# A change to a kernel

A Trainium2 kernel in raw Bass. Each change is traced through the code before it is run; then its result is given, and at the end why.

## The inputs

The reference program's inputs, by name, type and shape:

~~~text
L0_attn_x: float32 [4, 512, 256]
L0_attn_wq: float32 [256, 256]
L0_attn_wk: float32 [64, 256]
L0_attn_wv: float32 [64, 256]
L0_attn_wo: float32 [256, 256]
L0_ffn_SU_ug: float32 [256]
L0_ffn_SU_dp: float32 [1024]
L0_ffn_Wscale_ug: float32 [2048]
L0_ffn_Wscale_dp: float32 [256]
L0_ffn_W_up: float32 [1024, 256]
L0_ffn_W_gate: float32 [1024, 256]
L0_ffn_W_down: float32 [256, 1024]
L1_attn_weight_qkv: float32 [768, 256]
L1_attn_weight_out: float32 [256, 256]
L1_ffn_gate_weight: float32 [64, 256]
L1_ffn_e_score_correction_bias: float32 [64]
L1_ffn_gate_proj: float32 [64, 176, 256]
L1_ffn_up_proj: float32 [64, 176, 256]
L1_ffn_down_proj: float32 [64, 256, 176]
~~~

## The kernel

This version passes the check below. Parts that the changes do not touch are left out, as marked.

~~~python
import numpy as np
from contextlib import ExitStack
import concourse.bass as bass
from concourse import mybir
F32 = mybir.dt.float32
BF16 = mybir.dt.bfloat16
FP16 = mybir.dt.float16
U32 = mybir.dt.uint32
I32 = mybir.dt.int32
ALU = mybir.AluOpType
ACT = mybir.ActivationFunctionType
AX = mybir.AxisListType
P = 128
B, T, D = 4, 512, 256
TOK = B * T
NT = TOK // P
TPB = T // P
KD = D // P
# ... lines 19 to 33 left out
NE, TOPK, NG, TOPG = 64, 8, 8, 4
EPG = NE // NG
INTER1 = 176
HI1 = INTER1 // 2
RSCALE = 2.5
NBLK = (TOK * TOPK + NE * P) // P
BPN = 48
# ... lines 41 to 51 stand in the diff
def sbuf(ctx, nc, name, shape, dt=F32):
    return ctx.enter_context(nc.sbuf_tensor(name, shape, dt))
def psum(ctx, nc, name, shape, dt=F32):
    return ctx.enter_context(nc.psum_tensor(name, shape, dt))
def sems(ctx, nc, *names):
    return [ctx.enter_context(nc.semaphore(n)) for n in names]
def prime(eng, *semaphores):
    for s in semaphores:
        eng.sem_inc(s, 1)
def apart(eng, sem):
    eng.sem_inc(sem, 1)
class Chain:
    def __init__(self, eng, sem):
        self.eng, self.sem, self.base, self.n = eng, sem, 0, 0
    def did(self, ins):
        ins.then_inc(self.sem, 1)
        self.n += 1
    def last(self):
        self.eng.wait_ge(self.sem, self.base + self.n)
    def step(self, ins):
        self.did(ins)
        self.last()
    def enter(self, i, per):
        self.start = self.n
        self.base = i * per
    def leave(self, count, per):
        assert self.n - self.start == per, (self.n - self.start, per)
        self.base, self.n = 0, self.start + count * per
def layer0_dense(nc, t, x_sb, v_pad):
    ctx = ExitStack()
    with ctx:
        ident = sbuf(ctx, nc, "a_ident", [P, P])
# ... lines 84 to 111 left out
        sg = sbuf(ctx, nc, "a_sg", [P, 2, T])
        hT = sbuf(ctx, nc, "a_hT", [P, NI0, T])
        ps_gu = psum(ctx, nc, "a_ps_gu", [P, 4, 512])
# ... lines 115 to 117 left out
        (const_in, had_in, wgu_in, wd_in, wqkv_in, scale_in, dve_step, pool_step, had_ready, had_copied,
         down_had, down_copied, var_ready, std_ready, xn_ready, xT_ready, xT_copied,
         qkv_ready, qkv_copied, parts_ready, partsT_ready, partsT_copied, stored, gu_ready,
         silu_ready, h_ready, down_ready, added, w_ready, v_clear) = sems(
# ... lines 122 to 126 left out
        x_in = sems(ctx, nc, *(f"a_x_in{b}" for b in range(B)))
        block = ctx.enter_context(nc.Block())
        @block.sync
        def _(sp):
            prime(sp, stored)
            sp.dma_start(had[:, :, :], t["had"]).then_inc(had_in, 16)
            for m, name in enumerate(("w_gateT", "w_upT")):
                sp.dma_start(w_raw[:, :, m, :],
                             t[name].rearrange("(k p) i -> p k i", p=P)).then_inc(wgu_in, 16)
            sp.dma_start(wd_raw[:, :, :], t["w_downT"].rearrange("(j p) d -> p j d", p=P))\
              .then_inc(wd_in, 16)
            with sp.Fori(0, B) as n:
                sp.wait_ge(partsT_copied, 1 + (n + 1) * TPB)
                sp.dma_start(t["qk_parts"][bass.ds(n, 1)].rearrange("b m p s -> p (b m) s"),
                             stage[:, :, :]).then_inc(stored, 16)
            sp.wait_ge(stored, 1 + B * 16)
        @block.gpsimd
        def _(pool):
            pool.memset(v_pad[:, :, :, :], 0.0).then_inc(v_clear, 1)
            pool.wait_ge(v_clear, 1)
            pool.memset(v_pad[:, :, :, HD:HD + 1], 1.0).then_inc(v_clear, 1)
            ch = Chain(pool, pool_step)
            pool.wait_ge(down_copied, 1)
            src, dst = wd_a, wd_b
            for h in (1, 2, 4):
                a = src[:, :, :].rearrange("p (u r h) d -> p u r (h d)", r=2, h=h)
                o = dst[:, :, :].rearrange("p (u r h) d -> p u r (h d)", r=2, h=h)
                ch.did(nc.gpsimd.tensor_tensor(o[:, :, 0, :], a[:, :, 0, :], a[:, :, 1, :], ALU.add))
                ch.step(nc.gpsimd.tensor_tensor(o[:, :, 1, :], a[:, :, 0, :], a[:, :, 1, :], ALU.subtract))
                src, dst = dst, src
            pool.wait_ge(scale_in, 64)
            for j in range(NI0):
                ch.did(nc.gpsimd.tensor_scalar(dst[:, j, :], src[:, j, :], su_dp[:, j:j + 1], None,
                                               ALU.mult))
            ch.last()
            scale = ws_dp[:, :].rearrange("p (a d) -> p a d", a=1).to_broadcast([P, NI0, D])
            nc.gpsimd.tensor_tensor(w_down[:, :, :], dst[:, :, :], scale, ALU.mult).then_inc(w_ready, 1)
        @block.scalar
        def _(act):
# ... lines 166 to 173 left out
            for b in range(B):
                act.dma_start(x_sb[:, TPB * b:TPB * (b + 1), :],
                              t["x"][T * b:T * (b + 1), :].rearrange("(i p) d -> p i d", p=P))\
                   .then_inc(x_in[b], 16)
            act.dma_start(ident[:, :], t["ident"]).then_inc(const_in, 16)
# ... lines 179 to 184 left out
            for m in range(KD):
                for w in range(2):
                    for c in range(2):
                        s = (m * 2 + w) * 2 + c
                        act.wait_ge(had_ready, s + 1)
                        nc.scalar.activation(w_gu[:, m, w, c * 512:(c + 1) * 512], ps_gu[:, s % 4, :],
                                             ACT.Copy, scale=su_ug[:, m:m + 1]).then_inc(had_copied, 1)
# ... lines 192 to 194 left out
            nc.scalar.activation(wd_a[:, :, :].rearrange("p (c a) d -> p c (a d)", c=4),
                                 ps_gu[:, :, :], ACT.Copy).then_inc(down_copied, 1)
            act.wait_ge(v_clear, 2)
            with act.Fori(0, B) as n:
                act.wait_ge(gu_ready, 1 + n * NI0)
                for i in range(TPB):
                    act.wait_ge(xT_ready, 1 + n * TPB + i + 1)
                    nc.scalar.activation(xnT[:, :, i * P:(i + 1) * P],
                                         ps_x[:, i % 2, 0:D].rearrange("p (k c) -> p k c", k=KD),
                                         ACT.Copy).then_inc(xT_copied, 1)
# ... lines 205 to 216 left out
                for i in range(NI0):
# ... lines 218 to 222 left out
                    nc.scalar.activation(sg[:, i % 2, :], ps_gu[:, 2 * (i % 2), :], ACT.Silu,
                                         scale=ws_ug[:, 1, i:i + 1]).then_inc(silu_ready, 1)
# ... lines 225 to 229 left out
        def _(dve):
# ... lines 231 to 244 left out
            PER = TPB * 10
            with dve.Fori(0, B) as n:
# ... lines 247 to 284 left out
                def gate(i):
                    dve.wait_ge(silu_ready, n * NI0 + i + 1)
                    if i == 0:
                        dve.wait_ge(down_ready, 1 + n * TPB)
                    nc.vector.scalar_tensor_tensor(hT[:, i, :], ps_gu[:, 2 * (i % 2) + 1, :],
                                                   ws_ug[:, 0, i:i + 1], sg[:, i % 2, :],
                                                   ALU.mult, ALU.mult).then_inc(h_ready, 1)
# ... lines 292 to 306 left out
        def _(pe):
# ... lines 308 to 381 left out
def layer0_attention(nc, t, v_pad, yn):
    ctx = ExitStack()
    with ctx:
        ident = sbuf(ctx, nc, "b_ident", [P, P])
# ... lines 386 to 401 left out
        ps_y = psum(ctx, nc, "b_ps_y", [P, 512])
# ... lines 403 to 410 left out
        block = ctx.enter_context(nc.Block())
# ... lines 412 to 416 left out
        def _(sp):
            sp.dma_start(mask[:, :], t["mask"]).then_inc(mask_in, 16)
            def load_k(b):
# ... lines 420 to 423 left out
                for i in range(NP_):
                    for j in range(NP_):
                        r = (i * NP_ + j) * HD
                        slot, row = ((6, 0), (7, 0), (7, 64))[j]
# ... lines 428 to 466 left out
        def _(act):
            prime(act, exp_done, y_copied)
            for b in range(B):
                with act.Fori(0, REP) as h:
                    hi = h + b * REP
                    def copy_y(G):
                        act.wait_ge(pv_done, 1 + hi * 2 + G + 1)
                        act.wait_ge(yT_ready, 1 + hi * 2)
                        nc.scalar.activation(y_raw[:, G, :], ps_y[:, :], ACT.Copy).then_inc(y_copied, 1)
                    act.wait_ge(pv_done, 1 + hi * 2)
                    for g in range(HKV):
                        gi = hi * HKV + g
                        for u in range(3):
                            act.wait_ge(st_ready, gi * 3 + u + 1)
                            n = UCOL[u + 1] - UCOL[u]
                            nc.scalar.activation(probs[:, g, UCOL[u]:UCOL[u + 1]], ps_e[:, u, 0:n],
                                                 ACT.Exp, scale=SCALE0).then_inc(exp_done, 1)
                        if g == 6:
                            copy_y(0)
                    copy_y(1)
        @block.vector
        def _(dve):
# ... lines 489 to 552 left out
        def _(pe):
            prime(pe, pv_done, yT_ready)
            for ph in range(B + 1):
# ... lines 556 to 630 left out
                if ph < B:
# ... lines 632 to 636 left out
                    nc.tensor.transpose(ps_t[:, 0, :], rowmax[:, :, :, :].rearrange("p g r a -> p (g r a)"),
                                        ident[:, :]).then_inc(mT_ready, 1)
def layer1_front(nc, t, x_sb, yn, qkv1, logits):
    ctx = ExitStack()
    with ctx:
        ident = sbuf(ctx, nc, "c_ident", [P, P])
# ... lines 643 to 648 left out
        xT = sbuf(ctx, nc, "c_xT", [P, 2, KD, P])
# ... lines 650 to 656 left out
        ps_xT = psum(ctx, nc, "c_ps_xT", [P, 512])
        ps_r = psum(ctx, nc, "c_ps_r", [P, 512])
        ps_qkv = psum(ctx, nc, "c_ps_qkv", [P, 2, 2, 512])
        (w_in, step, y_ready, yT_ready, yT_copied, o_ready, var_ready, std_ready, xn_ready,
         xn_stored, xT_ready, xT_copied, r_ready, r_copied, qkv_ready, qkv_copied, waits) = sems(
            ctx, nc, *("c_" + s for s in (
                "w_in step y_ready yT_ready yT_copied o_ready var_ready std_ready xn_ready "
                "xn_stored xT_ready xT_copied r_ready r_copied qkv_ready qkv_copied waits").split()))
        block = ctx.enter_context(nc.Block())
# ... lines 666 to 674 left out
        def _(sp):
            prime(sp, xn_stored)
            sp.dma_start(ident[:, :], t["ident"]).then_inc(w_in, 16)
            for w, name in ((w_o, "woT"), (w_r, "routerT"), (w_qkv, "w_qkv1T")):
                sp.dma_start(w[:, :, :], t[name].rearrange("(k p) i -> p k i", p=P)).then_inc(w_in, 16)
            def store(n, r, more):
                sp.wait_ge(xn_ready, n + 1)
                sp.dma_start(t["rows"][0:TOK].rearrange("(n p) d -> n p d", p=P)[bass.ds(n, 1), :, 0:D]
                             .rearrange("a p d -> p (a d)"), xn[:, r, :])\
                  .then_inc(xn_stored, 16)
            tiles(sp, store)
            sp.wait_ge(xn_stored, 1 + NT * 16)
        @block.gpsimd
        def _(pool):
            def copy(n, r, more):
                pool.wait_ge(yT_ready, 1 + (n + (r - 1) if r else n))
                nc.gpsimd.tensor_copy(y_cur[:, r, :], tile_of(yn, n)).then_inc(y_ready, 1)
            tiles(pool, copy)
        @block.scalar
        def _(act):
            prime(act, yT_copied, xT_copied, r_copied, qkv_copied)
            def copy_yT(n, r):
                act.wait_ge(yT_ready, 1 + n + 1)
                nc.scalar.activation(yT[:, r], ps_yT[:, 0:D].rearrange("p (k c) -> p k c", k=KD),
                                     ACT.Copy).then_inc(yT_copied, 1)
# ... lines 700 to 705 left out
            def tile(n, r, more):
                act.wait_ge(xT_ready, 1 + n + 1)
                nc.scalar.activation(xT[:, r], ps_xT[:, 0:D].rearrange("p (k c) -> p k c", k=KD),
                                     ACT.Copy).then_inc(xT_copied, 1)
# ... lines 710 to 714 left out
                nc.scalar.activation(tile_of(logits, n), ps_r[:, 0:NE], ACT.Copy).then_inc(r_copied, 1)
                act.wait_ge(qkv_ready, n + 1)
                nc.scalar.activation(tile_of(qkv1, n).rearrange("p (a c) -> p a c", a=2),
                                     ps_qkv[:, r, :, 0:384], ACT.Copy).then_inc(qkv_copied, 1)
            tiles(act, tile)
        @block.vector
        def _(dve):
            prime(dve, var_ready)
            ch = Chain(dve, step)
            def tile(n, r):
                dve.wait_ge(o_ready, n + 1)
                x = tile_of(x_sb, n)
                ch.step(nc.vector.tensor_tensor(x, x, ps_o[:, 0:D], ALU.add))
                apart(dve, waits)
                ch.step(nc.vector.bn_stats(stats[:, :], x))
                apart(dve, waits)
                ch.step(nc.vector.bn_aggr(mv[:, :], stats[:, :]))
                nc.vector.tensor_scalar(var[:, :], mv[:, 1:2], EPS, None, ALU.add).then_inc(var_ready, 1)
                dve.wait_ge(std_ready, n + 1)
                ch.step(nc.vector.reciprocal(rstd[:, :], std[:, :]))
                dve.wait_ge(xT_ready, 1 + (n - 1 if r else n))
                dve.wait_ge(xn_stored, 1 + ((n - 1 if r else n) * 16))
                nc.vector.tensor_scalar(xn[:, r, :], x, mv[:, 0:1], rstd[:, :],
                                        ALU.subtract, ALU.mult).then_inc(xn_ready, 1)
# ... lines 739 to 744 left out
        def _(pe):
            prime(pe, yT_ready, xT_ready)
            pe.wait_ge(w_in, 64)
            def transpose_y(n, r):
                pe.wait_ge(y_ready, n + 1)
                pe.wait_ge(yT_copied, 1 + n)
# ... lines 751 to 754 left out
            def output(n, r):
                pe.wait_ge(yT_copied, 1 + n + 1)
# ... lines 757 to 760 left out
                ins.then_inc(o_ready, 1)
# ... lines 762 to 764 left out
            def tile(n, r, more):
# ... lines 766 to 768 left out
                pe.wait_ge(xT_copied, 1 + n)
# ... lines 770 to 772 left out
                ins.then_inc(xT_ready, 1)
                if more == 2:
                    transpose_y(n + 2, r)
                pe.wait_ge(xT_copied, 1 + n + 1)
# ... lines 777 to 782 left out
                for c in range(2):
                    for k in range(KD):
                        ins = nc.tensor.matmul(ps_qkv[:, r, c, 0:384], xT[:, r, k, :],
                                               w_qkv[:, k, c * 384:(c + 1) * 384],
# ... lines 787 to 793 stand in the diff
        sums = sbuf(ctx, nc, "d_sums", [P, 2, P], BF16)
        order = sbuf(ctx, nc, "d_order", [P, 2, NG, NG])
        bias = sbuf(ctx, nc, "d_bias", [P, NE])
        tok_id = sbuf(ctx, nc, "d_tok_id", [P, NT])
# ... lines 798 to 808 stand in the diff
        tb = sbuf(ctx, nc, "d_tb", [P, NT * NE])
        hi = sbuf(ctx, nc, "d_hi", [P, NT * NG, 4])
        lo = sbuf(ctx, nc, "d_lo", [P, NT * NG, 4])
# ... lines 812 to 822 left out
        pos = sbuf(ctx, nc, "d_pos", [P, 2, NT * 8])
# ... lines 824 to 826 left out
        oh_b = sbuf(ctx, nc, "d_oh_b", [P, NOH, NLOAD], FP16)
        ps_cum = psum(ctx, nc, "d_ps_cum", [P, 2, 512])
        ps_tot = psum(ctx, nc, "d_ps_tot", [P, 512])
        ps_inv = psum(ctx, nc, "d_ps_inv", [P, 512])
        (bias_in, const_in, step, sig_done, sel_ready, cum_ready, pos_ready, oh_ready, oh_ready_pool, oh_used, be_ready, be_out,
         be_in, w_ready, w_out, zeroed, cleared) = sems(
            ctx, nc, *("d_" + s for s in (
# ... lines 834 to 846 stand in the diff
            sp.dma_start(sums[:, :, :], t["sums"]).then_inc(const_in, 16)
            sp.dma_start(order[:, :, :, :].rearrange("p a g h -> p (a g h)"),
                         t["order"].partition_broadcast(P)).then_inc(const_in, 16)
            sp.dma_start(tok_id[:, :], t["tok_id"]).then_inc(const_in, 16)
            sp.dma_start(iota[:, :], t["iota"].partition_broadcast(P)).then_inc(const_in, 16)
# ... lines 852 to 861 stand in the diff
            sp.wait_ge(be_ready, 1)
            sp.dma_start(t["blocks"].rearrange("(c p) -> p c", p=P), be_i[:, :],
# ... lines 864 to 867 left out
            sp.dma_start(block_expert[:, :], t["blocks"].rearrange("(a c) -> a c", a=1))\
              .then_inc(be_in, 16)
# ... lines 870 to 876 stand in the diff
            pool.wait_ge(const_in, 6 * 16)
            pool.wait_ge(pos_ready, 1)
            for j in range(POOL - 1, NT * 8, POOL):
                one_hots(pool, nc.gpsimd, j, oh_ready_pool)
        @block.scalar
        def _(act):
            nc.scalar.activation(sc[:, :, :], logits[:, :, :], ACT.Sigmoid).then_inc(sig_done, 1)
        @block.vector
        def _(dve):
            ch = Chain(dve, step)
            V = nc.vector
            def tt(out, a, b, op):
                ch.step(V.tensor_tensor(out, a, b, op))
# ... lines 890 to 916 left out
            for x, y in ((ta, 0), (tb, 1)):
                x4 = x[:, :].rearrange("p (n g) -> p n g", g=NG * NG)
# ... lines 919 to 938 left out
            tt(w[:, :, :], sc[:, :, :], sel[:, :, :], ALU.mult)
            ch.step(V.tensor_reduce(wsum[:, :], w[:, :, :], AX.X, ALU.add))
            ch.step(V.tensor_scalar(wsum[:, :], wsum[:, :], 1e-20, None, ALU.add))
            ch.step(V.reciprocal(wsum[:, :], wsum[:, :]))
            ch.step(V.tensor_scalar(wsum[:, :], wsum[:, :], RSCALE, None, ALU.mult))
            V.tensor_tensor(w[:, :, :], w[:, :, :],
                            wsum[:, :].rearrange("p (n a) -> p n a", a=1).to_broadcast([P, NT, NE]),
                            ALU.mult).then_inc(w_ready, 1)
            dve.wait_ge(cum_ready, 1)
            ch.step(V.tensor_scalar(nb[:, 0, :], ps_tot[:, 0:NE], (P - 1) / 2, 1.0 / P, ALU.add, ALU.mult))
            ch.step(V.tensor_scalar(nb[:, 0, :], nb[:, 0, :], 2.0 ** 23, None, ALU.add))
            ch.step(V.tensor_scalar(nb[:, 0, :], nb[:, 0, :], -2.0 ** 23, 1.0, ALU.add, ALU.max))
            src = 0
            for k in range(6):
                a, b = nb[:, src, :], nb[:, 1 + k % 2, :]
                ch.did(V.tensor_copy(b[:, 0:1 << k], a[:, 0:1 << k]))
# ... lines 955 to 974 left out
            ch.did(V.tensor_scalar(pos_i[:, 0, :], slot_i[:, :], P - 1, None, ALU.bitwise_and))
            ch.step(V.tensor_scalar(pos_i[:, 1, :], slot_i[:, :], 7, None, ALU.logical_shift_right))
            V.tensor_copy(pos[:, :, :], pos_i[:, :, :]).then_inc(pos_ready, 1)
            dve.wait_ge(pos_ready, 1)
            for j in range(NT * 8):
# ... lines 980 to 989 stand in the diff
            pe.wait_ge(sel_ready, 1)
            half = NT // 2
            for a in range(2):
                nc.tensor.matmul(ps_cum[:, a, :], sums[:, 0, :],
                                 selb[:, a * half:(a + 1) * half, :].rearrange("p n e -> p (n e)"),
                                 start=True, stop=False, skip_group_check=True)
                last = (a + 1) * half - 1
# ... lines 997 to 1007 left out
            for j in range(NT * 8):
                if j % POOL == POOL - 1:
                    pe.wait_ge(oh_ready_pool, 2 * (j // POOL + 1))
                else:
# ... lines 1012 to 1021 stand in the diff
        w_o = sbuf(ctx, nc, "e_w_o", [P, KD, D])
# ... lines 1023 to 1034 stand in the diff
        e1 = sbuf(ctx, nc, "e_e1", [P, PAIRS, H1])
# ... lines 1036 to 1072 stand in the diff
            sp.dma_start(iota[:, :], t["iota_f"].partition_broadcast(P)).then_inc(const_in, 16)
            sp.dma_start(w_o[:, :, :], t["wo1T"].rearrange("(k p) i -> p k i", p=P))\
              .then_inc(const_in, 16)
            def landed(e):
                sp.wait_ge(w_in[e % NW], (e // NW + 1) * 32)
                sp.sem_inc(w_ready, 1)
            for e in range(NE):
# ... lines 1080 to 1086 stand in the diff
                             t["e_down"][e].rearrange("p k d -> p (k d)")).then_inc(w_in[s], 16)
                if e:
                    landed(e - 1)
# ... lines 1090 to 1182 stand in the diff
                if k == 1:
                    ch.step(V.tensor_reduce(s.rearrange("p m h -> p (m h)"),
                                            prod[:, 0:m, :].rearrange("p m (h d) -> p (m h) d", d=DH1),
                                            AX.X, ALU.add))
# ... lines 1187 to 1200 left out
                if k == 7:
                    ch.step(V.tensor_tensor(
# ... lines 1203 to 1205 left out
                        .to_broadcast([P, m, H1, DH1]), ALU.mult))
                if k == 8:
                    V.tensor_reduce(y1[:, :], prod[:, 0:m, :].rearrange("p m d -> p d m"),
# ... lines 1209 to 1282 stand in the diff
                        ins = nc.tensor.transpose(ps_yT[:, a * P:(a + 1) * P],
                                                  y1[:, a * P:(a + 1) * P], ident[:, :])
                    ins.then_inc(yT_ready, 1)
                if k == 10:
                    pe.wait_ge(yT_copied, n * B + l + 1)
                    for a in range(KD):
# ... lines 1289 to 1328 stand in the diff
    with ctx:
        x_sb = sbuf(ctx, nc, "x_sb", [P, NT, D])
        yn = sbuf(ctx, nc, "yn", [P, NT, D])
        with nc.sbuf_tensor("v_pad", [P, NT, HKV, VW], F32) as v_pad:
            layer0_dense(nc, t, x_sb, v_pad)
# ... lines 1334 to 1346 stand in the diff
    h = np.array([[1.0]])
    while h.shape[0] < P:
        h = np.block([[h, h], [h, -h]])
    c["had"] = np.stack([h / 16, -h / 16, h / 32], axis=1).astype(np.float32)
    c["ident"] = np.eye(P, dtype=np.float32)
    causal = np.where(np.arange(P)[None, :] > np.arange(P)[:, None], -3e38, 0.0)
    c["mask"] = np.concatenate([np.zeros((P, T - P)), causal], axis=1).astype(np.float32)
    c["causal"] = causal.T.astype(np.dtype("bfloat16"))
    before = np.arange(P)[:, None] < np.arange(P)[None, :]
    c["sums"] = np.stack([before, np.ones((P, P))], axis=1).astype(np.dtype("bfloat16"))
# ... lines 1357 to 1364 stand in the diff
    pad = np.zeros((2, SROWS - MROW, T))
    pad[1, 0:NP_] = 1.0
    c["pad"] = pad.astype(np.dtype("bfloat16"))
    c["identb"] = np.eye(P).astype(np.dtype("bfloat16"))
# ... lines 1369 to 1408 left out
~~~

## The check

Each version is built for the chip and then run in the instruction-level simulator with its race detector on. The run must end, and the outputs must be finite and agree with the reference within bounds. A version can fail by a data race, a semaphore race, a deadlock, NaN or inf, wrong values, a read of memory that it has not written, or a refusal by the build. The simulator fills memory that was never written with NaN and refuses most reads of bytes that still belong to an earlier tile. The race detector takes semaphore waits and drains, with what follows from them, as order. Queue order serves between TensorE's matmuls and transposes, except in the row-tile case below; on another engine it does not order a compute instruction's write after an earlier compute instruction's read, whatever the distance. It also counts as data races, when nothing orders them, two engines on one PSUM bank and 32-partition quadrant, reads included; two matmuls from different row tiles of one tiling mode into one bank and quadrant; and two Pool instructions in which different Q7 cores both read or both write the same 16 partitions, the cores being counted from each operand's start partition. A wait on an engine's compute instruction covers its earlier compute instructions. Most reads of SBUF or PSUM bytes last written under another tensor's name are refused, padding included.

## Change 1, to the kernel above

~~~diff
--- before.py
+++ after.py
@@ -41,11 +41,11 @@
 assert NBLK == TPB * BPN
 NLOAD = NBLK + 4
 ROW = D + NE
+PAD0 = 8
 SCRATCH = {
     "qk_parts": ((B, NP_ * 2 + 2, P, T), BF16),
-    "rows": ((TOK + P, ROW), F32),
-    "sums_a": ((TOK + P, D), F32),
-    "sums_b": ((TOK + P, D), F32),
+    "rows": ((TOK + PAD0 + P, ROW), F32),
+    "y8": (((TOK + PAD0 + P) * TOPK, D), F32),
     "blocks": ((2 * P,), I32),
     "blocks_f": ((2 * P,), F32),
 }
@@ -787,7 +787,7 @@
                                                start=(k == 0), stop=(k == KD - 1))
                 ins.then_inc(qkv_ready, 1)
             tiles(pe, tile)
-def layer1_routing(nc, t, logits, block_expert, expert_f, inv, last):
+def layer1_routing(nc, t, logits, block_expert, expert_f, inv, dst, last):
     ctx = ExitStack()
     with ctx:
         NOH, POOL = 10, 5
@@ -798,11 +798,15 @@
         iota = sbuf(ctx, nc, "d_iota", [P, NLOAD], FP16)
         blk_id = sbuf(ctx, nc, "d_blk_id", [P, 2])
         pad_id = sbuf(ctx, nc, "d_pad_id", [P, 1])
-        zeros = sbuf(ctx, nc, "d_zeros", [P, TOK * D // P])
+        zeros = sbuf(ctx, nc, "d_zeros", [P, ROW])
         val = sbuf(ctx, nc, "d_val", [P, NT, NE])
         v8 = sbuf(ctx, nc, "d_v8", [P, NT, 8])
         w = sbuf(ctx, nc, "d_w", [P, NT, NE])
         is_pad = sbuf(ctx, nc, "d_is_pad", [P, NLOAD])
+        code = sbuf(ctx, nc, "d_code", [P, NLOAD])
+        token = sbuf(ctx, nc, "d_token", [P, NLOAD], I32)
+        rank = sbuf(ctx, nc, "d_rank", [P, NLOAD], I32)
+        inv_f = sbuf(ctx, nc, "d_inv_f", [P, NLOAD])
         sc = sbuf(ctx, nc, "d_sc", [P, NT, NE])
         s4 = sbuf(ctx, nc, "d_s4", [P, NT, NE])
         ta = sbuf(ctx, nc, "d_ta", [P, NT * NE])
@@ -834,13 +838,16 @@
                 "bias_in const_in step sig_done sel_ready cum_ready pos_ready oh_ready oh_ready_pool oh_used be_ready be_out "
                 "be_in w_ready w_out zeroed cleared").split()))
         block = ctx.enter_context(nc.Block())
+        def slot_code(j):
+            i, k = j // 8, j % 8
+            return 2.0 ** (2 * k + i // (NT // 2) - 7)
         def one_hots(eng, E, j, ready):
             if j >= NOH:
                 eng.wait_ge(oh_used, j - NOH + 1)
             E.tensor_scalar(oh_p[:, j % NOH, :], iota[:, 0:P], pos[:, 0, j:j + 1],
                             tok_id[:, j // 8:j // 8 + 1], ALU.is_equal, ALU.mult).then_inc(ready, 1)
-            E.tensor_scalar(oh_b[:, j % NOH, :], iota[:, :], pos[:, 1, j:j + 1], None,
-                            ALU.is_equal).then_inc(ready, 1)
+            E.tensor_scalar(oh_b[:, j % NOH, :], iota[:, :], pos[:, 1, j:j + 1], slot_code(j),
+                            ALU.is_equal, ALU.mult).then_inc(ready, 1)
         @block.sync
         def _(sp):
             sp.dma_start(bias[:, :], t["router_bias"].partition_broadcast(P)).then_inc(bias_in, 16)
@@ -852,10 +859,7 @@
             sp.dma_start(blk_id[:, :], t["blk_id"]).then_inc(const_in, 16)
             sp.dma_start(pad_id[:, :], t["pad_id"]).then_inc(const_in, 16)
             sp.wait_ge(zeroed, 1)
-            for name in ("sums_a", "sums_b"):
-                sp.dma_start(t[name][0:TOK].rearrange("(p a) d -> p (a d)", p=P), zeros[:, :])\
-                  .then_inc(cleared, 16)
-            sp.dma_start(t["rows"][TOK:TOK + P, :], zeros[:, 0:ROW]).then_inc(cleared, 16)
+            sp.dma_start(t["rows"][TOK + PAD0:TOK + PAD0 + P, :], zeros[:, :]).then_inc(cleared, 16)
             sp.wait_ge(w_ready, 1)
             sp.dma_start(t["rows"][0:TOK, D:ROW].rearrange("(n p) e -> p n e", p=P), w[:, :, :])\
               .then_inc(w_out, 16)
@@ -870,7 +874,7 @@
             sp.dma_start(expert_f[:, :], t["blocks_f"].partition_broadcast(P)).then_inc(be_in, 16)
             sp.wait_ge(be_in, 32)
             sp.wait_ge(w_out, 16)
-            sp.wait_ge(cleared, 48)
+            sp.wait_ge(cleared, 16)
         @block.gpsimd
         def _(pool):
             pool.memset(zeros[:, :], 0.0).then_inc(zeroed, 1)
@@ -980,10 +984,17 @@
                 if j % POOL != POOL - 1:
                     one_hots(dve, V, j, oh_ready)
             dve.wait_ge(oh_used, NT * 8)
-            ch.step(V.tensor_scalar(is_pad[:, :], ps_inv[:, 0:NLOAD], 0.0, pad_id[:, :],
-                                    ALU.is_equal, ALU.mult))
-            ch.step(V.scalar_tensor_tensor(inv[:, :], ps_inv[:, 0:NLOAD], -1.0, is_pad[:, :],
-                                           ALU.add, ALU.add))
+            ch.did(V.tensor_scalar(is_pad[:, :], ps_inv[:, 0:NLOAD], 0.0, pad_id[:, :],
+                                   ALU.is_equal, ALU.mult))
+            ch.step(V.tensor_copy(code[:, :], ps_inv[:, 0:NLOAD]))
+            bits = code[:, :].bitcast(I32)
+            ch.did(V.tensor_scalar(token[:, :], bits, 13, 2 * 1024 - 1,
+                                   ALU.logical_shift_right, ALU.bitwise_and))
+            ch.step(V.tensor_scalar(rank[:, :], bits, 24, None, ALU.logical_shift_right))
+            tt(inv_f[:, :], token[:, :], is_pad[:, :], ALU.add)
+            ch.did(V.tensor_copy(inv[:, :], inv_f[:, :]))
+            ch.step(V.tensor_scalar(inv_f[:, :], inv_f[:, :], float(TOPK), -60.0, ALU.mult, ALU.add))
+            ch.step(V.tensor_tensor(dst[:, :], inv_f[:, :], rank[:, :], ALU.add))
         @block.tensor
         def _(pe):
             pe.wait_ge(const_in, 6 * 16)
@@ -1012,10 +1023,10 @@
                     pe.wait_ge(oh_ready, 2 * (j - j // POOL + 1))
                 nc.tensor.matmul(ps_inv[:, 0:NLOAD], oh_p[:, j % NOH, :], oh_b[:, j % NOH, :],
                                  start=(j == 0), stop=(j == NT * 8 - 1)).then_inc(oh_used, 1)
-def layer1_experts(nc, t, x_sb, qkv1, block_expert, expert_f, inv, last):
+def layer1_experts(nc, t, x_sb, qkv1, block_expert, expert_f, inv, dst, last):
     ctx = ExitStack()
     with ctx:
-        NS, NW, NY = 4, 8, 4
+        NS, NW, NY, NQ = 6, 8, 4, 4
         PAIRS = B * (B + 1) // 2
         ident = sbuf(ctx, nc, "e_ident", [P, P])
         iota = sbuf(ctx, nc, "e_iota", [P, NE])
@@ -1023,12 +1034,12 @@
         w_gu = sbuf(ctx, nc, "e_w_gu", [P, NW, KD, 2 * INTER1])
         w_d = sbuf(ctx, nc, "e_w_d", [HI1, NW, 2, D])
         x = sbuf(ctx, nc, "e_x", [P, NS, ROW])
-        xT = sbuf(ctx, nc, "e_xT", [P, KD, P])
+        xT = sbuf(ctx, nc, "e_xT", [P, 2, KD * P])
         pick = sbuf(ctx, nc, "e_pick", [P, NE])
-        weight = sbuf(ctx, nc, "e_weight", [P, 2])
-        sg = sbuf(ctx, nc, "e_sg", [P, INTER1])
-        h = sbuf(ctx, nc, "e_h", [P, INTER1])
-        hT = sbuf(ctx, nc, "e_hT", [HI1, 2, P])
+        weight = sbuf(ctx, nc, "e_weight", [P, NQ])
+        sg = sbuf(ctx, nc, "e_sg", [P, 2, INTER1])
+        h = sbuf(ctx, nc, "e_h", [P, 2, INTER1])
+        hT = sbuf(ctx, nc, "e_hT", [HI1, 2, 2 * P])
         y = sbuf(ctx, nc, "e_y", [P, NY, D])
         prod = sbuf(ctx, nc, "e_prod", [P, B, D])
         s1 = sbuf(ctx, nc, "e_s1", [P, PAIRS, H1])
@@ -1036,37 +1047,31 @@
         mx = sbuf(ctx, nc, "e_mx", [P, H1])
         y1 = sbuf(ctx, nc, "e_y1", [P, D])
         yT = sbuf(ctx, nc, "e_yT", [P, KD, P])
-        ps_xT = psum(ctx, nc, "e_ps_xT", [P, 512])
+        ps_xT = psum(ctx, nc, "e_ps_xT", [P, 2, D])
         ps_gu = psum(ctx, nc, "e_ps_gu", [P, 2, 512])
-        ps_hT = psum(ctx, nc, "e_ps_hT", [P, 512])
-        ps_y = psum(ctx, nc, "e_ps_y", [P, 512])
+        ps_hT = psum(ctx, nc, "e_ps_hT", [P, 2, 2 * P])
+        ps_y = psum(ctx, nc, "e_ps_y", [P, 2, D])
         ps_yT = psum(ctx, nc, "e_ps_yT", [P, 512])
         ps_o = psum(ctx, nc, "e_ps_o", [P, 512])
         (const_in, w_ready, xT_ready, xT_copied, weighed, gu_ready, silu_ready, h_ready, hT_ready,
          hT_copied, y_ready, y_copied, waits, step, s_ready, e_ready, y1_ready, yT_ready,
-         yT_copied, o_ready, cleared) = sems(
+         yT_copied, o_ready) = sems(
             ctx, nc, *("e_" + s for s in (
                 "const_in w_ready xT_ready xT_copied weighed gu_ready silu_ready h_ready hT_ready "
                 "hT_copied y_ready y_copied waits step s_ready e_ready y1_ready yT_ready "
-                "yT_copied o_ready cleared").split()))
+                "yT_copied o_ready").split()))
         x_in = sems(ctx, nc, *(f"e_x_in{i}" for i in range(NS)))
         w_in = sems(ctx, nc, *(f"e_w_in{i}" for i in range(NW)))
-        added = sems(ctx, nc, "e_added0", "e_added1")
+        y_out = sems(ctx, nc, *(f"e_y_out{i}" for i in range(NY)))
         block = ctx.enter_context(nc.Block())
-        def part(c):
-            x = c - 1
+        def part(j):
+            n, x = divmod(j, BPN)
             if x < 4 * B:
-                return x // 4, x % 4
+                return n, x // 4, x % 4
             x -= 4 * B + 1
             if x < 0:
-                return B - 1, 5
-            return (x // 7, 6 + x % 7) if x < 7 * B else (0, None)
-        def steps(eng, body):
-            with eng.Fori(0, TPB) as n:
-                for c in range(1, BPN + 1):
-                    body(n, n * BPN + c, c)
-        def use(n, c, of):
-            return n * (BPN // of) + c // of
+                return n, B - 1, 5
+            return (n, x // 7, 6 + x % 7) if x < 7 * B else (n, 0, None)
         @block.sync
         def _(sp):
             sp.dma_start(ident[:, :], t["ident"]).then_inc(const_in, 16)
@@ -1080,7 +1085,7 @@
                 s = e % NW
                 if e >= NW:
                     blocks = sp.value_load(last[0:1, e - NW:e - NW + 1], min_val=1, max_val=NBLK)
-                    sp.wait_ge(y_ready, 1 + blocks)
+                    sp.wait_ge(y_ready, blocks)
                 sp.dma_start(w_gu[:, s].rearrange("p k i -> p (k i)"),
                              t["e_gu"][e].rearrange("p k i -> p (k i)")).then_inc(w_in[s], 16)
                 sp.dma_start(w_d[:, s].rearrange("p k d -> p (k d)"),
@@ -1090,93 +1095,85 @@
             landed(NE - 1)
         @block.gpsimd
         def _(pool):
-            pool.memset(y[:, 0, :], 0.0).then_inc(cleared, 1)
-            pool.wait_ge(cleared, 1)
-            for a in range(2):
-                for r in (0, P // 2):
-                    pool.dma_start(t[("sums_a", "sums_b")[a]][TOK + r:TOK + r + P // 2, :],
-                                   y[r:r + P // 2, 0, :]).then_inc(added[a], 16)
             def gather(j):
                 pool.indirect_dma_start(x[:, j % NS, :], None, t["rows"],
                                         bass.IndirectOffsetOnAxis(inv[:, j:j + 1], 0))\
                     .then_inc(x_in[j % NS], 16)
             for j in range(NS):
                 gather(j)
-            for j in range(1, NBLK + 1):
-                if j + NS - 1 < NLOAD - 2:
-                    pool.wait_ge(xT_ready, j)
-                    pool.wait_ge(weighed, j)
+            for j in range(NBLK):
+                pool.wait_ge(y_copied, j + 1)
+                pool.indirect_dma_start(t["y8"], bass.IndirectOffsetOnAxis(dst[:, j:j + 1], 0),
+                                        y[:, j % NY, :], None).then_inc(y_out[j % NY], 16)
+                if j + NS < NBLK:
+                    pool.wait_ge(xT_ready, j + 1)
+                    pool.wait_ge(weighed, j + 1)
                     apart(pool, waits)
-                    gather(j + NS - 1)
-                a = (j - 1) % 2
-                pool.wait_ge(y_copied, 1 + j)
-                pool.wait_ge(added[a], 32 + (j - 1) // 2 * 16)
-                apart(pool, waits)
-                pool.indirect_dma_start(t[("sums_a", "sums_b")[a]],
-                                        bass.IndirectOffsetOnAxis(inv[:, j - 1:j], 0),
-                                        y[:, (j - 1) % NY, :], None, compute_op=ALU.add)\
-                    .then_inc(added[a], 16)
-            for a in range(2):
-                pool.wait_ge(added[a], 32 + NBLK // 2 * 16)
-            for s in range(NS):
-                pool.wait_ge(x_in[s], (NLOAD - 2 - s + NS - 1) // NS * 16)
+                    gather(j + NS)
+            for b in range(NY):
+                pool.wait_ge(y_out[b], NBLK // NY * 16)
         @block.scalar
         def _(act):
-            prime(act, y_copied)
-            def silu(j, c):
+            def silu(j):
                 act.wait_ge(gu_ready, j + 1)
-                act.wait_ge(h_ready, j)
-                nc.scalar.activation(sg[:, :], ps_gu[:, c % 2, 0:INTER1], ACT.Silu)\
+                if j >= 2:
+                    act.wait_ge(h_ready, j - 1)
+                nc.scalar.activation(sg[:, j % 2, :], ps_gu[:, j % 2, 0:INTER1], ACT.Silu)\
                   .then_inc(silu_ready, 1)
-            silu(0, 0)
-            def step(n, j, c):
-                l, k = part(c)
+            def copy_y(j):
+                act.wait_ge(y_ready, j + 1)
+                act.wait_ge(weighed, j + 1)
+                if j >= NY:
+                    act.wait_ge(y_out[j % NY], j // NY * 16)
+                nc.scalar.activation(y[:, j % NY, :], ps_y[:, j % 2, :], ACT.Copy,
+                                     scale=weight[:, j % NQ:j % NQ + 1]).then_inc(y_copied, 1)
+            for j in range(NBLK + 2):
+                n, l, k = part(j) if j < NBLK else (0, 0, None)
+                if j < NBLK:
+                    silu(j)
                 if k == 10:
                     act.wait_ge(yT_ready, n * B + l + 1)
                     nc.scalar.activation(yT[:, :, :], ps_yT[:, 0:D].rearrange("p (k c) -> p k c", k=KD),
                                          ACT.Copy).then_inc(yT_copied, 1)
-                silu(j, c)
-                a = (c - 1) % 2
-                act.wait_ge(y_ready, 1 + j)
-                act.wait_ge(weighed, j)
-                act.wait_ge(added[a], 16 + use(n, c - 1, 2) * 16)
-                nc.scalar.activation(y[:, (c - 1) % NY, :], ps_y[:, 0:D], ACT.Copy, scale=weight[:, a:a + 1])\
-                  .then_inc(y_copied, 1)
                 if k == 5:
                     act.wait_ge(s_ready, n * B + B)
                     nc.scalar.activation(e1[:, :, :], s1[:, :, :], ACT.Exp,
                                          scale=SCALE1).then_inc(e_ready, 1)
-            steps(act, step)
+                if j >= 2:
+                    copy_y(j - 2)
         @block.vector
         def _(dve):
-            prime(dve, hT_copied)
             V = nc.vector
             ch = Chain(dve, step)
-            def copy_x(j, c):
+            def copy_x(j):
                 dve.wait_ge(xT_ready, j + 1)
-                V.tensor_copy(xT[:, :, :].rearrange("p k c -> p (k c)"), ps_xT[:, 0:D])\
-                 .then_inc(xT_copied, 1)
-            def weigh(j, c):
-                V.scalar_tensor_tensor(pick[:, :], iota[:, :], expert_f[:, bass.ds(j, 1)],
-                                       x[:, c % NS, D:ROW], ALU.is_equal, ALU.mult,
-                                       accum_out=weight[:, c % 2:c % 2 + 1]).then_inc(weighed, 1)
-            def gate(j, c):
+                V.tensor_copy(xT[:, j % 2, :], ps_xT[:, j % 2, :]).then_inc(xT_copied, 1)
+            def weigh(j):
+                if j >= NQ:
+                    dve.wait_ge(y_copied, j - NQ + 1)
+                if j:
+                    dve.wait_ge(weighed, j)
+                V.scalar_tensor_tensor(pick[:, :], iota[:, :], expert_f[:, j:j + 1],
+                                       x[:, j % NS, D:ROW], ALU.is_equal, ALU.mult,
+                                       accum_out=weight[:, j % NQ:j % NQ + 1]).then_inc(weighed, 1)
+            def gate(j):
                 dve.wait_ge(silu_ready, j + 1)
-                dve.wait_ge(hT_ready, j)
-                V.tensor_tensor(h[:, :], sg[:, :], ps_gu[:, c % 2, INTER1:2 * INTER1],
+                if j >= 2:
+                    dve.wait_ge(hT_ready, j - 1)
+                V.tensor_tensor(h[:, j % 2, :], sg[:, j % 2, :], ps_gu[:, j % 2, INTER1:2 * INTER1],
                                 ALU.mult).then_inc(h_ready, 1)
             def copy_h(j):
                 dve.wait_ge(hT_ready, j + 1)
-                dve.wait_ge(y_ready, 1 + j)
-                V.tensor_copy(hT[:, :, :].rearrange("p k c -> p (k c)"), ps_hT[0:HI1, 0:2 * P])\
-                 .then_inc(hT_copied, 1)
+                if j >= 2:
+                    dve.wait_ge(y_ready, j - 1)
+                V.tensor_copy(hT[:, j % 2, :], ps_hT[0:HI1, j % 2, :]).then_inc(hT_copied, 1)
             def attention(n, l, k):
                 i = n * B + l
                 m = l + 1
                 s, e = (x[:, l * m // 2:l * m // 2 + m, :] for x in (s1, e1))
                 def cols(a, b, c):
                     x4 = qkv1[:, :, c * D:(c + 1) * D].rearrange("p (l n) d -> p l n d", n=TPB)
-                    return x4[:, a:b, bass.ds(n, 1), :].rearrange("p l n d -> p l (n d)")
+                    return x4[:, a:b, n, :]
                 if k == 0:
                     ch.step(V.tensor_tensor(prod[:, 0:m, :], cols(l, l + 1, 0).to_broadcast([P, m, D]),
                                             cols(0, m, 1), ALU.mult))
@@ -1209,74 +1206,76 @@
                                     AX.X, ALU.add).then_inc(y1_ready, 1)
                 if k == 11:
                     dve.wait_ge(o_ready, i + 1)
-                    o = x_sb[:, :, :].rearrange("p (l n) d -> p l n d", n=TPB)
-                    o = o[:, l, bass.ds(n, 1), :].rearrange("p n d -> p (n d)")
+                    o = x_sb[:, :, :].rearrange("p (l n) d -> p l n d", n=TPB)[:, l, n, :]
                     ch.step(V.tensor_tensor(o, o, ps_o[:, 0:D], ALU.add))
-            copy_x(0, 0)
-            weigh(0, 0)
-            gate(0, 0)
-            copy_x(1, 1)
-            PER = B * 8
-            with dve.Fori(0, TPB) as n:
-                ch.enter(n, PER)
-                for c in range(1, BPN + 1):
-                    j = n * BPN + c
+            copy_x(0)
+            weigh(0)
+            for j in range(NBLK + 1):
+                if j + 1 < NBLK:
+                    copy_x(j + 1)
+                if j >= 1:
                     copy_h(j - 1)
-                    gate(j, c)
-                    copy_x(j + 1, c + 1)
-                    dve.wait_ge(weighed, j)
-                    dve.wait_ge(y_copied, 1 + j - 1)
-                    weigh(j, c)
-                    attention(n, *part(c))
-                ch.leave(TPB, PER)
+                if j < NBLK:
+                    gate(j)
+                if j + 1 < NBLK:
+                    weigh(j + 1)
+                if j < NBLK:
+                    attention(*part(j))
         @block.tensor
         def _(pe):
-            prime(pe, y_ready)
             pe.wait_ge(const_in, 48)
-            def transpose_x(n, j, c):
-                pe.wait_ge(x_in[c % NS], (use(n, c, NS) + 1) * 16)
-                pe.wait_ge(xT_copied, j)
+            def transpose_x(j):
+                pe.wait_ge(x_in[j % NS], (j // NS + 1) * 16)
+                if j >= 2:
+                    pe.wait_ge(xT_copied, j - 1)
                 for k in range(KD):
-                    ins = nc.tensor.transpose(ps_xT[:, k * P:(k + 1) * P],
-                                              x[:, c % NS, k * P:(k + 1) * P], ident[:, :])
+                    ins = nc.tensor.transpose(ps_xT[:, j % 2, k * P:(k + 1) * P],
+                                              x[:, j % NS, k * P:(k + 1) * P], ident[:, :])
                 ins.then_inc(xT_ready, 1)
             def expert_of(j):
-                return pe.value_load(block_expert[0:1, bass.ds(j, 1)], min_val=0, max_val=NE - 1)
-            def gate_up(j, c, expert):
+                return pe.value_load(block_expert[0:1, j:j + 1], min_val=0, max_val=NE - 1)
+            def gate_up(j, expert):
                 pe.wait_ge(xT_copied, j + 1)
                 pe.wait_ge(w_ready, expert + 1)
                 for k in range(KD):
                     ins = nc.tensor.matmul(
-                        ps_gu[:, c % 2, 0:2 * INTER1], xT[:, k, :],
+                        ps_gu[:, j % 2, 0:2 * INTER1], xT[:, j % 2, k * P:(k + 1) * P],
                         w_gu[:, bass.ds(expert & (NW - 1), 1), k, :].rearrange("p a i -> p (a i)"),
                         start=(k == 0), stop=(k == KD - 1))
                 ins.then_inc(gu_ready, 1)
             def transpose_h(j):
                 pe.wait_ge(h_ready, j + 1)
-                pe.wait_ge(hT_copied, 1 + j)
+                if j >= 2:
+                    pe.wait_ge(hT_copied, j - 1)
                 for k in range(2):
-                    ins = nc.tensor.transpose(ps_hT[0:HI1, k * P:(k + 1) * P],
-                                              h[:, k * HI1:(k + 1) * HI1], ident[:, :])
+                    ins = nc.tensor.transpose(ps_hT[0:HI1, j % 2, k * P:(k + 1) * P],
+                                              h[:, j % 2, k * HI1:(k + 1) * HI1], ident[:, :])
                 ins.then_inc(hT_ready, 1)
             def down(j, expert):
-                pe.wait_ge(hT_copied, 1 + j + 1)
-                pe.wait_ge(y_copied, 1 + j)
+                pe.wait_ge(hT_copied, j + 1)
+                if j >= 2:
+                    pe.wait_ge(y_copied, j - 1)
                 for k in range(2):
                     ins = nc.tensor.matmul(
-                        ps_y[:, 0:D], hT[:, k, :],
+                        ps_y[:, j % 2, :], hT[:, j % 2, k * P:(k + 1) * P],
                         w_d[:, bass.ds(expert & (NW - 1), 1), k, :].rearrange("p a d -> p (a d)"),
                         start=(k == 0), stop=(k == 1))
                 ins.then_inc(y_ready, 1)
-            transpose_x(0, 0, 0)
-            gate_up(0, 0, expert_of(0))
-            transpose_x(0, 1, 1)
-            def step(n, j, c, before):
-                expert = expert_of(j)
-                transpose_h(j - 1)
-                gate_up(j, c, expert)
-                transpose_x(n, j + 1, c + 1)
-                down(j - 1, before)
-                l, k = part(c)
+            transpose_x(0)
+            now, before, oldest = expert_of(0), None, None
+            for j in range(NBLK + 2):
+                after = None
+                if j < NBLK:
+                    gate_up(j, now)
+                if j + 1 < NBLK:
+                    after = expert_of(j + 1)
+                    transpose_x(j + 1)
+                if 1 <= j <= NBLK:
+                    transpose_h(j - 1)
+                if j >= 2:
+                    down(j - 2, oldest)
+                now, before, oldest = after, now, before
+                n, l, k = part(j) if j < NBLK else (0, 0, None)
                 if k == 9:
                     pe.wait_ge(y1_ready, n * B + l + 1)
                     for a in range(KD):
@@ -1289,40 +1288,38 @@
                         ins = nc.tensor.matmul(ps_o[:, 0:D], yT[:, a, :], w_o[:, a, :],
                                                start=(a == 0), stop=(a == KD - 1))
                     ins.then_inc(o_ready, 1)
-                return expert
-            with pe.Fori(0, TPB) as n:
-                expert = expert_of(n * BPN)
-                for c in range(1, BPN + 1):
-                    expert = step(n, n * BPN + c, c, expert)
 def layer1_combine(nc, t, x_sb):
     ctx = ExitStack()
     with ctx:
-        sums = [sbuf(ctx, nc, f"f_sums_{s}", [P, NT, D]) for s in "ab"]
+        NB = 8
+        y8 = sbuf(ctx, nc, "f_y8", [P, NB, TOPK, D])
+        total = sbuf(ctx, nc, "f_total", [P, NT, D])
         step, ready, stored = sems(ctx, nc, "f_step", "f_ready", "f_stored")
-        sums_in = sems(ctx, nc, *(f"f_sums_in{b}" for b in range(B)))
+        y_in = sems(ctx, nc, *(f"f_y_in{b}" for b in range(NB)))
         block = ctx.enter_context(nc.Block())
-        def part(x, b):
-            return x[b * T:(b + 1) * T, :].rearrange("(i p) d -> p i d", p=P)
         @block.sync
         def _(sp):
-            for b in range(B):
-                for x, name in zip(sums, ("sums_a", "sums_b")):
-                    sp.dma_start(x[:, b * TPB:(b + 1) * TPB, :], part(t[name], b))\
-                      .then_inc(sums_in[b], 16)
-            for b in range(B):
-                sp.wait_ge(ready, b + 1)
-                sp.dma_start(part(t["out"], b), sums[0][:, b * TPB:(b + 1) * TPB, :])\
-                  .then_inc(stored, 16)
-            sp.wait_ge(stored, B * 16)
+            for i in range(NT):
+                b = i % NB
+                if i >= NB:
+                    sp.wait_ge(step, i - NB + 1)
+                sp.dma_start(y8[:, b].rearrange("p k d -> p (k d)"),
+                             t["y8"][i * P * TOPK:(i + 1) * P * TOPK].rearrange("(p k) d -> p (k d)", k=TOPK))\
+                  .then_inc(y_in[b], 16)
+        @block.scalar
+        def _(act):
+            for i in range(NT):
+                act.wait_ge(ready, i + 1)
+                act.dma_start(t["out"][i * P:(i + 1) * P, :], total[:, i, :]).then_inc(stored, 16)
+            act.wait_ge(stored, NT * 16)
         @block.vector
         def _(dve):
-            for b in range(B):
-                a = slice(b * TPB, (b + 1) * TPB)
-                dve.wait_ge(sums_in[b], 32)
-                nc.vector.tensor_tensor(sums[0][:, a, :], sums[0][:, a, :], sums[1][:, a, :], ALU.add)\
-                  .then_inc(step, 1)
-                dve.wait_ge(step, b + 1)
-                nc.vector.tensor_tensor(sums[0][:, a, :], sums[0][:, a, :], x_sb[:, a, :], ALU.add)\
+            for i in range(NT):
+                dve.wait_ge(y_in[i % NB], (i // NB + 1) * 16)
+                nc.vector.tensor_reduce(total[:, i, :], y8[:, i % NB].rearrange("p k d -> p d k"),
+                                        AX.X, ALU.add).then_inc(step, 1)
+                dve.wait_ge(step, i + 1)
+                nc.vector.tensor_tensor(total[:, i, :], total[:, i, :], x_sb[:, i, :], ALU.add)\
                   .then_inc(ready, 1)
 def kernel_program(nc, t):
     ctx = ExitStack()
@@ -1334,13 +1331,14 @@
             layer0_attention(nc, t, v_pad, yn)
         qkv1 = sbuf(ctx, nc, "qkv1", [P, NT, 3 * D])
         inv = sbuf(ctx, nc, "inv", [P, NLOAD], U32)
+        dst = sbuf(ctx, nc, "dst", [P, NLOAD], U32)
         block_expert = sbuf(ctx, nc, "block_expert", [1, 2 * P], I32)
         expert_f = sbuf(ctx, nc, "expert_f", [P, 2 * P])
         last = sbuf(ctx, nc, "last", [1, NE], I32)
         with nc.sbuf_tensor("logits", [P, NT, NE], F32) as logits:
             layer1_front(nc, t, x_sb, yn, qkv1, logits)
-            layer1_routing(nc, t, logits, block_expert, expert_f, inv, last)
-        layer1_experts(nc, t, x_sb, qkv1, block_expert, expert_f, inv, last)
+            layer1_routing(nc, t, logits, block_expert, expert_f, inv, dst, last)
+        layer1_experts(nc, t, x_sb, qkv1, block_expert, expert_f, inv, dst, last)
         layer1_combine(nc, t, x_sb)
 def constants():
     c = {}
@@ -1357,8 +1355,9 @@
     g = np.arange(NG)
     c["order"] = np.stack([g[None, :] < g[:, None], g[None, :] > g[:, None]])\
         .astype(np.float32).reshape(-1)
-    c["tok_id"] = (1 + np.arange(P)[:, None] + P * np.arange(NT)[None, :]).astype(np.float32)
-    c["pad_id"] = (1 + TOK + np.arange(P)[:, None]).astype(np.float32)
+    c["tok_id"] = (1 + (np.arange(P)[:, None] + P * (np.arange(NT)[None, :] % (NT // 2))) / 1024.0)\
+        .astype(np.float32)
+    c["pad_id"] = (TOK + PAD0 + np.arange(P)[:, None]).astype(np.float32)
     c["iota_f"] = np.arange(NE).astype(np.float32)
     c["blk_id"] = (np.arange(P)[:, None] + P * np.arange(2)[None, :]).astype(np.float32)
     c["iota"] = np.arange(NLOAD).astype(np.float16)
~~~

### Trace

1. Hunks in order.
- SCRATCH: `PAD0 = 8`; `rows` has 2184 rows; `y8` has 17472 rows and replaces `sums_a/b`.
- Routing buffers: `zeros` shrinks to 320 columns; `code`, `token`, `rank`, `inv_f` and `dst` are new.
- One-hots: `oh_b` is scaled by `slot_code(j)`.
- sync: one clear instead of three, and `cleared` is waited at 16.
- Routing tail: decoding of `ps_inv` into `inv` and `dst`.
- Experts: `NS` 6, `NQ` 4; `xT`, `sg`, `h`, `hT` are doubled; `ps_xT`, `ps_hT`, `ps_y` become `[P, 2, 256]`, one bank each; `y_out` replaces `added`; the `Fori` loops are unrolled.
- Pool: plain scatters into `y8`.
- ACT, DVE, PE: new waits, with `down` two blocks behind.
- Combine: reduction over 8 rows of `y8`.
- Program and constants: `dst`, `tok_id`, `pad_id`.

2. Encoding. `tok_id` is 1 + m/1024 with m = p + 128·(i % 8), ten mantissa bits, exact in FP16. `slot_code` is 2^(2k + i//8 − 7), from 2^-7 to 2^8, also exact in FP16. A filled slot gets one product, with fp32 exponent field 120 + 2k + i//8. Bits >> 13 & 2047 give 1024·(i//8) + m = 128i + p, the token. Bits >> 24 give 60 + k. With i=9, k=3, p=5: m=133, field 127, token 1157, rank 63, dst 8·1157 − 60 + 63 = 9259 = 8·1157 + 3. Correct.

3. Pads. The code is 0, so token and rank are 0 and `is_pad` is 2056 + p. `inv` is 2056 + p, within the cleared rows 2056 to 2183. `dst` is 16388 + 8p, from 16388 to 17404: above the last real row 16383 and below 17472. Inside one DMA the indices are distinct. The bounds close.

4. Clears. One DMA of 16 on `cleared`, waited at 16. `zeros[:, :]` is 128 × 320, matching the destination. Closed.

5. Routing tail, access by access. `ch.did(... is_pad ...)` and `ch.step(... code ...)` both read `ps_inv`, and the step waits for both. `token` and `rank` both read `code`, and the step waits again. `tt(inv_f, token, is_pad)` waits. Then come
`ch.did(V.tensor_copy(inv[:, :], inv_f[:, :]))`
`ch.step(V.tensor_scalar(inv_f[:, :], inv_f[:, :], float(TOPK), -60.0, ...))`.
Is anything between the copy's read of `inv_f` and the second instruction's write of it? `did` only does `ins.then_inc(self.sem, 1)` and `self.n += 1`. The wait lives in `last`, which `step` calls after its own instruction. So no wait or drain lies between. Both are Vector instructions, and the check does not let queue order cover a write after an earlier read there. This is an unordered write after read on `d_inv_f`, on every schedule. The Trainium skill's Vector page describes a per-instruction pipeline flush, yet calls it a start-to-start gap and not a data-visibility fence, so it gives no order to rely on.

6. Neighbouring `did` uses. `ch.did(... pos_i[:, 0, :] ...)` followed by `pos_i[:, 1, :]` reads one source and writes disjoint halves, so it has no such overlap. The defect is particular to the reuse of `inv_f`.

7. Space. The combine block holds `y8` 65536, `total` 16384, `x_sb` 16384, `yn` 16384, `qkv1` 49152 and about 4 KB of small tensors per partition: near 168 KB, under 208 KB. The expert block grows by about 7 KB. PSUM is 1+2+1+1+1+1 = 7 banks. No refusal is seen.

8. `ps_xT`: two halves in one bank. Can `transpose_x(j)` write while `copy_x(j-1)` reads? At PE trip j−1, `gate_up(j-1)` waits `xT_copied` ≥ j before `transpose_x(j)`. For j=1 that is `xT_copied` ≥ 1, so copy 0 is done. Closed.

9. `ps_hT`: `transpose_h(j)` against `copy_h(j-1)`. `transpose_h(j)` waits `h_ready` ≥ j+1, which is `gate(j)`, and DVE issues `copy_h(j-1)` before `gate(j)`. A wait on an engine's compute instruction covers its earlier compute instructions. Closed.

10. `ps_y`: `down(j)` against `copy_y(j-1)`. `down(2)` waits `hT_copied` ≥ 3 and `y_copied` ≥ 1, so only `copy_y(0)` is known done. `copy_y(1)` comes at ACT trip 3, after `silu(3)`. Could another chain cover it? `down(2)` is at PE trip 4, after `transpose_h(3)`, which waits `gate(3)`, which waits `silu_ready` ≥ 4, that is `silu(3)`. `copy_y(1)` is after `silu(3)`, so it is not covered. `weigh(4)` waits `y_copied` ≥ 1 only. No gather has to wait that early: `transpose_x(5)` uses an initial gather. So TensorE may write half 0 while ScalarE reads half 1 of one 2 KiB bank. In a middle trip, `down(100)` asks for `y_copied` ≥ 99, while `copy_y(99)` makes it 100. `transpose_x(103)` adds only `y_copied` ≥ 98 through its gather. The Trainium skill's PSUM page says a TensorE write and a ScalarE read on one bank and quadrant collide even on disjoint columns. This is a second data race.

11. Scatters. Is scatter j ordered after j−1? Pool waits only `y_copied` ≥ j+1, and `copy_y(j)` waits for scatter j−4 through `y_out`. Padding in successive blocks at the same p names the same row 16388 + 8p, so those DRAM writes overlap without order. The bytes are zero either way because `weight` is 0. Whether the detector resolves indirect rows is unknown, so the verdict does not lean on it.

12. Slots of `y`, `x` and `weight`. `copy_y(4)` waits `y_out[0]` ≥ 16. `gather(6)` waits `xT_ready` ≥ 1 and `weighed` ≥ 1. `weigh(4)` waits `y_copied` ≥ 1. Each semaphore of `x_in` and `y_out` has one DMA in flight. The final `y_out[b]` wait is 48·16 for 48 scatters. Closed.

13. Progress. `weigh(i+1)` needs `copy_y(i-3)`, which needs `down(i-3)` at PE trip i−1, which needs `gate(i-2)`; that is earlier on DVE. Gather 6 needs `copy_y(0)`, and PE uses x 6 at trip 5, after `down(0)` at trip 2. No cycle.

14. Combine. Slot b is reloaded after `step` ≥ i − 7, the reduction of tile i−8. Every real row 0 to 16383 is written once, and Pool's final waits cover it. Closed.

15. Weighing. The values and counts hold. The first fault met is in routing: the write of `inv_f` right behind the unordered copy that reads it, certain on every schedule. The `ps_y` bank overlap follows in the experts, then possibly the padding rows. The forecast is a data race.

Verdict before the run: it fails with a data race (chance of passing: 4 in 100).

### Result

The version failed with a data race.

~~~text
PsumBankConflict: PSUM bank conflict (core 0): PE WRITE(e_ps_y) and the earlier Activation READ(e_ps_y) both use PSUM bank 4, partitions 0-31, and nothing orders them: the earlier instruction is Activation instruction #621 and engine PE is only synchronized with Activation instructions through #620.
Prior Instruction I-9441 : ACT Activation wait:S[e_weighed]>=1 out=[dt.float32@e_y_set:[[1024, 128], [1, 256]]] in=[dt.float32@e_ps_y_set:[[512, 128], [1, 256]], 0, dt.float32@e_weight_set:[[4, 128], [1, 1]], 0] func=ActivationFunctionType.Copy  update:S[e_y_copied]++1
Current Instruction I-13413 :  PE Matmult out=[dt.float32@e_ps_y_set+256:[[512, 128], [1, 256]]] in=[dt.float32@e_w_d_set:R[PE_tmp_13411][[4096, 88], [1, 256]], dt.float32@e_hT_set+256:[[512, 88], [1, 128]]] start_tensor_calc=True stop_tensor_calc=False tile_size=(128, 128) tile_position=(0, 0) 
~~~

## Why change 1 failed

Another version passed the same check. Against the failing version (the hunks that bear on the fault; 8 others are left out):

~~~diff
--- before.py
+++ after.py
@@ -806,7 +805,8 @@
         code = sbuf(ctx, nc, "d_code", [P, NLOAD])
         token = sbuf(ctx, nc, "d_token", [P, NLOAD], I32)
         rank = sbuf(ctx, nc, "d_rank", [P, NLOAD], I32)
-        inv_f = sbuf(ctx, nc, "d_inv_f", [P, NLOAD])
+        row = sbuf(ctx, nc, "d_row", [P, NLOAD])
+        pad_row = sbuf(ctx, nc, "d_pad_row", [P, NLOAD])
         sc = sbuf(ctx, nc, "d_sc", [P, NT, NE])
         s4 = sbuf(ctx, nc, "d_s4", [P, NT, NE])
         ta = sbuf(ctx, nc, "d_ta", [P, NT * NE])
@@ -984,17 +985,19 @@
                 if j % POOL != POOL - 1:
                     one_hots(dve, V, j, oh_ready)
             dve.wait_ge(oh_used, NT * 8)
-            ch.did(V.tensor_scalar(is_pad[:, :], ps_inv[:, 0:NLOAD], 0.0, pad_id[:, :],
-                                   ALU.is_equal, ALU.mult))
+            ch.did(V.tensor_scalar(is_pad[:, :], ps_inv[:, 0:NLOAD], 0.0, None, ALU.is_equal))
             ch.step(V.tensor_copy(code[:, :], ps_inv[:, 0:NLOAD]))
             bits = code[:, :].bitcast(I32)
             ch.did(V.tensor_scalar(token[:, :], bits, 13, 2 * 1024 - 1,
                                    ALU.logical_shift_right, ALU.bitwise_and))
-            ch.step(V.tensor_scalar(rank[:, :], bits, 24, None, ALU.logical_shift_right))
-            tt(inv_f[:, :], token[:, :], is_pad[:, :], ALU.add)
-            ch.did(V.tensor_copy(inv[:, :], inv_f[:, :]))
-            ch.step(V.tensor_scalar(inv_f[:, :], inv_f[:, :], float(TOPK), -60.0, ALU.mult, ALU.add))
-            ch.step(V.tensor_tensor(dst[:, :], inv_f[:, :], rank[:, :], ALU.add))
+            ch.did(V.tensor_scalar(rank[:, :], bits, 24, None, ALU.logical_shift_right))
+            ch.step(V.tensor_tensor(pad_row[:, :], pad_row[:, :], is_pad[:, :], ALU.mult))
+            ch.did(V.scalar_tensor_tensor(inv[:, :], is_pad[:, :], pad_id[:, 0:1], token[:, :],
+                                          ALU.mult, ALU.add))
+            ch.step(V.scalar_tensor_tensor(row[:, :], token[:, :], float(TOPK), rank[:, :],
+                                           ALU.mult, ALU.add))
+            ch.step(V.scalar_tensor_tensor(dst[:, :], row[:, :], -60.0, pad_row[:, :],
+                                           ALU.add, ALU.add))
         @block.tensor
         def _(pe):
             pe.wait_ge(const_in, 6 * 16)
@@ -1047,10 +1050,10 @@
         mx = sbuf(ctx, nc, "e_mx", [P, H1])
         y1 = sbuf(ctx, nc, "e_y1", [P, D])
         yT = sbuf(ctx, nc, "e_yT", [P, KD, P])
-        ps_xT = psum(ctx, nc, "e_ps_xT", [P, 2, D])
+        ps_xT = psum(ctx, nc, "e_ps_xT", [P, 512])
         ps_gu = psum(ctx, nc, "e_ps_gu", [P, 2, 512])
-        ps_hT = psum(ctx, nc, "e_ps_hT", [P, 2, 2 * P])
-        ps_y = psum(ctx, nc, "e_ps_y", [P, 2, D])
+        ps_hT = psum(ctx, nc, "e_ps_hT", [P, 512])
+        ps_y = psum(ctx, nc, "e_ps_y", [P, 512])
         ps_yT = psum(ctx, nc, "e_ps_yT", [P, 512])
         ps_o = psum(ctx, nc, "e_ps_o", [P, 512])
         (const_in, w_ready, xT_ready, xT_copied, weighed, gu_ready, silu_ready, h_ready, hT_ready,
@@ -1125,7 +1128,7 @@
                 act.wait_ge(weighed, j + 1)
                 if j >= NY:
                     act.wait_ge(y_out[j % NY], j // NY * 16)
-                nc.scalar.activation(y[:, j % NY, :], ps_y[:, j % 2, :], ACT.Copy,
+                nc.scalar.activation(y[:, j % NY, :], ps_y[:, 0:D], ACT.Copy,
                                      scale=weight[:, j % NQ:j % NQ + 1]).then_inc(y_copied, 1)
             for j in range(NBLK + 2):
                 n, l, k = part(j) if j < NBLK else (0, 0, None)
@@ -1245,19 +1248,19 @@
                 ins.then_inc(gu_ready, 1)
             def transpose_h(j):
                 pe.wait_ge(h_ready, j + 1)
-                if j >= 2:
-                    pe.wait_ge(hT_copied, j - 1)
+                if j:
+                    pe.wait_ge(hT_copied, j)
                 for k in range(2):
-                    ins = nc.tensor.transpose(ps_hT[0:HI1, j % 2, k * P:(k + 1) * P],
+                    ins = nc.tensor.transpose(ps_hT[0:HI1, k * P:(k + 1) * P],
                                               h[:, j % 2, k * HI1:(k + 1) * HI1], ident[:, :])
                 ins.then_inc(hT_ready, 1)
             def down(j, expert):
                 pe.wait_ge(hT_copied, j + 1)
-                if j >= 2:
-                    pe.wait_ge(y_copied, j - 1)
+                if j:
+                    pe.wait_ge(y_copied, j)
                 for k in range(2):
                     ins = nc.tensor.matmul(
-                        ps_y[:, j % 2, :], hT[:, j % 2, k * P:(k + 1) * P],
+                        ps_y[:, 0:D], hT[:, j % 2, k * P:(k + 1) * P],
                         w_d[:, bass.ds(expert & (NW - 1), 1), k, :].rearrange("p a d -> p (a d)"),
                         start=(k == 0), stop=(k == 1))
                 ins.then_inc(y_ready, 1)
~~~

The rule is in the message and the check: TensorE and ScalarE may not share a PSUM bank and quadrant unordered. The Trainium skill's PSUM page says the same.

`ps_y` became `[P, 2, D]`: two halves of 1024 bytes, together one 2 KiB bank, the message's bank 4. `down` was relaxed as though they were separate banks: `if j >= 2: pe.wait_ge(y_copied, j - 1)`.

The message's offsets and `e_weighed>=1` give the pair: I-9441 is `copy_y(0)`, reading half 0, and I-13413 is `down(1)`, writing at +256. `down(1)` has no `y_copied` wait. Before it PE runs `transpose_h(2)`, which needs `gate(2)` and so `silu(2)`. ScalarE issues `silu(2)` just before `copy_y(0)`. That is likely the #620 the message stops at, with the copy as #621.

The repair's `if j: pe.wait_ge(y_copied, j)` orders each write after the previous copy, which is the cure. Going back to one shared `ps_y` region makes that wait necessary for the data too. The kernel before the change waited `1 + j` on a primed semaphore, the same order.

On a chip the results would suffer if the two overlap in time: that page reports `PSUM_COLLISION` and wrong data for colliding reads, even on disjoint columns.

The trace in hindsight. Step 10 found the reported mechanism, but placed behind another fault and starting one block late, at `down(2)` against `copy_y(1)`. That pair is real, yet `down(1)` against `copy_y(0)` comes earlier and is the one reported.

Step 15 is false in "The first fault met is in routing": the fault reported is on `e_ps_y`, in the experts.

The `inv_f` write behind the copy has no wait between, as step 5 says, but the run went past it into the experts without a report on it (not run on its own). The passing version lacks it, since `row` replaces `inv_f` and `inv` is computed directly.

The padding overlap of step 11 stays open. No verdict step rested on left-out lines.

To carry over. When a PSUM buffer is split into halves and its waits are relaxed by one use, work out whether the halves lie in different 2 KiB banks. If they share one, check the wait for the first reuse, j = 1, as well as later ones.
